# A change to a kernel

A Trainium2 kernel in raw Bass. Each change is traced through the code before it is run; then its result is given, and at the end why.

## The inputs

From the reference program:

~~~python
kernel_name = 'mk_conv_seq_d2_conv_nchw512_d00502'
_drawn_inputs = setup_inputs
def setup_inputs(seed: int = 0):
    np.random.seed(seed)
    _w = jnp.asarray
    def _rec_inputs():
        import jax
        import jax.numpy as jnp
        _gk = jax.random.key(seed)
        x = -9.26e-05 + 0.9999 * jax.random.normal(jax.random.fold_in(_gk, 1), (8, 512, 96, 96), jnp.float32)
        return x
    x = _rec_inputs()
    def _L0_conv_setup():
        import jax, jax.numpy as jnp
        import numpy as np
        N, C, H, W = (8, 512, 96, 96)
        CQK = C // 8
        NEG = -1e+30
        key = jax.random.key(seed)
        ks = jax.random.split(key, 8)
        s = 0.02
        return {'x': jax.random.normal(ks[0], (N, C, H, W), dtype=jnp.float32), 'wq': jax.random.normal(ks[1], (CQK, C), dtype=jnp.float32) * s, 'bq': jax.random.normal(ks[2], (CQK,), dtype=jnp.float32) * s, 'wk': jax.random.normal(ks[3], (CQK, C), dtype=jnp.float32) * s, 'bk': jax.random.normal(ks[4], (CQK,), dtype=jnp.float32) * s, 'wv': jax.random.normal(ks[5], (C, C), dtype=jnp.float32) * s, 'bv': jax.random.normal(ks[6], (C,), dtype=jnp.float32) * s, 'gamma': jnp.float32(0.5)}
    _L0_conv_all = _L0_conv_setup()
    _L0_conv_in = {k: v for k, v in _L0_conv_all.items() if k in ('wq', 'bq', 'wk', 'bk', 'wv', 'bv', 'gamma', )}
    del _L0_conv_all
    def _L1_conv_setup():
        import jax, jax.numpy as jnp
        import numpy as np
        import jax.scipy.linalg as jsl
        EPS = 0.001
        GROUP_SIZE = 16
        key = jax.random.key(seed)
        x = jax.random.normal(key, (32, 512, 56, 56), dtype=jnp.float32)
        return {'x': x}
    _L1_conv_all = _L1_conv_setup()
    _L1_conv_in = {k: v for k, v in _L1_conv_all.items() if k in ()}
    del _L1_conv_all
    return {
        "x": x,
        "L0_conv_wq": _L0_conv_in["wq"],
        "L0_conv_bq": _L0_conv_in["bq"],
        "L0_conv_wk": _L0_conv_in["wk"],
        "L0_conv_bk": _L0_conv_in["bk"],
        "L0_conv_wv": _L0_conv_in["wv"],
        "L0_conv_bv": _L0_conv_in["bv"],
        "L0_conv_gamma": _L0_conv_in["gamma"],
    }
def setup_inputs(seed=0):
    import zlib
    import numpy as np
    out = dict(_drawn_inputs(seed))
    spreads = {}
    factors = {'L0_conv_bq': 8.0, 'L0_conv_bk': 8.0, 'L0_conv_bv': 8.0}
    for name, (base, spread) in spreads.items():
        noise = np.random.default_rng([zlib.crc32(name.encode()), seed]).standard_normal(out[name].shape)
        drawn = base * np.exp(spread * noise) if base else spread * noise
        out[name] = jnp.asarray(drawn.astype(out[name].dtype))
    for name, factor in factors.items():
        out[name] = (out[name] * factor).astype(out[name].dtype)
    return out
~~~

## The kernel

This version passes the check below. Parts that the changes do not touch are left out, as marked.

~~~python
from contextlib import ExitStack
import numpy as np
import concourse.bass as bass
from concourse import mybir
def criss_cross_whitening_kernel(nc, x, wq_t, bq, wk_t, bk, wv_t, bv, gamma, out):
    F32 = mybir.dt.float32
    F16 = mybir.dt.float16
    F32R = mybir.dt.float32r
    ALU = mybir.AluOpType
    ACT = mybir.ActivationFunctionType
    AX = mybir.AxisListType
    N, C, H, W = x.shape
    P = 128
    HW = H * W
    D = wq_t.shape[1]
    KC = C // P
    TP = 256
    NT = HW // TP
    SUB = TP // P
    TQ = 384
    NQ = HW // TQ
    QS = 6
    R = 8
    NG = H // R
    LS = 128
    RT = 4
    NTR = 2 * H // RT
    TB = 512
    NB = HW // TB
    SB = TB // P
    GS, EPS = 16, 0.001
    GROUPS = C // GS
    BPC = P // GS
    GC = 2 * P + 2
    HALF_TOP = 2.0 ** 15
    ATT_UP = 2.0 ** 14
    QP = 6
    PX = HW // QP
    assert NG % QP == 0 and NG // 4 == 3 and NG % 6 == 0 and NQ % QS == 0 and NB % 3 == 0 and NG % 3 == 0
    assert H == W and NT % 6 == 0 and NB % 2 == 0 and NG % 4 == 0 and H % R == 0 and KC % 2 == 0
    PAIR_A = NT
    EARLY = {25: ((0, 0), (0, 1)), 26: ((0, 2), (0, 3)), 27: ((0, 4), (0, 5)), 28: ((0, 6), (0, 7)), 29: ((0, 8),),
             30: ((1, 0), (1, 1)), 31: ((1, 2), (1, 3)), 32: ((1, 4), (1, 5)), 33: ((0, 9), (1, 6)), 34: ((1, 7),)}
    EARLY_GROUPS = [group for t in sorted(EARLY) for group in EARLY[t]]
    NE = len(EARLY_GROUPS)
    GROUPS_LEFT = [(1, 8), (1, 9), (0, 10), (1, 10), (0, 11), (1, 11)]
    GROUPS_LEFT += [(cc, a) for cc in range(2) for a in range(NG, 2 * NG)]
    GROUPS_LEFT += [(cc, a) for cc in range(2, KC) for a in range(2 * NG)]
    NA = len(GROUPS_LEFT)
    DONE = [max(k for k, (c, a) in enumerate(GROUPS_LEFT) if c == cc) + 1 for cc in range(KC)]
    assert sorted(EARLY_GROUPS + GROUPS_LEFT) == [(cc, a) for cc in range(KC) for a in range(2 * NG)]
    PAIR_USES = PAIR_A + NA
    PAIR_READY = NA
    LINES = 2 * NG
    BANK_G = NTR
    BANK_USES = BANK_G + KC * NB
    UNITS = SUB * NT
    E_FIRST = 2
    C_SPLIT = E_FIRST + QP - 2
    C_FIRST = C_SPLIT + QP
    S_TILE = C_FIRST + QP + 2
    F_TILE = S_TILE + 2
    T_FIRST = F_TILE + 1
    TPT = 4
    X_AHEAD = 2
    R_LOAD = S_TILE
    R_BIAS = R_LOAD + 3
    Y_PIECE = 3 * TB
    YP = HW // Y_PIECE
    VS = 6
    TURNS = {DONE[0] + 1 + b // 2: ((0, b - b % 2), (0, b - b % 2 + 1)) for b in range(NB)}
    PRODUCTS = {k + 2: blocks for k, blocks in TURNS.items()}
    for cc in range(1, KC - 1):
        TURNS.update({DONE[cc] + 1 + b: ((cc, b),) for b in range(NB)})
        PRODUCTS.update({DONE[cc] + 4 + b: ((cc, b),) for b in range(NB)})
    RES = {k + 1 + VS: (blocks[0][0] + 2, p) for p in range(YP) for k, blocks in TURNS.items()
# ... lines 77 to 79 left out
    BIASED = KC * YP
    def first_group(t):
        if E_FIRST <= t < E_FIRST + QP:
            return (t - E_FIRST) * 2
        if C_FIRST <= t < C_FIRST + QP:
            return NG + (t - C_FIRST) * 2
        return None
    SMALL = 6
    CHAIN0 = 5
    BOUNDS = 14
    x_px = x.rearrange("n (k p) h w -> n p k (h w)", p=P)
    out_px = out.rearrange("n (k p) h w -> n k p (h w)", p=P)
    v_dram = nc.dram_tensor("v_dram", [N, KC, HW, 2, P], F16)
    y_dram = nc.dram_tensor("y_dram", [N, KC, P, HW], F32)
    v_rows = v_dram[:, :, :, :, :].rearrange("n k (y x) h c -> n k x y (h c)", x=W)
    v_cols = v_dram[:, :, :, :, :].rearrange("n k (y x) h c -> n k y x (h c)", x=W)
    v_tile = v_dram[:, :, :, :, :].rearrange("n k (q s) h c -> n q k (s h c)", s=SUB)
    gram_dram = nc.dram_tensor("gram_dram", [C, GC], F32)
    wmat_dram = nc.dram_tensor("wmat_dram", [GROUPS, GS, GS], F32)
    wbias_dram = nc.dram_tensor("wbias_dram", [GROUPS, GS], F32)
    ctx = ExitStack()
    with ctx:
        def sb(name, shape):
            return ctx.enter_context(nc.sbuf_tensor(name, shape, F32))
        def sem(name):
            return ctx.enter_context(nc.semaphore(name))
        qk = sb("qk", [P, 2, HW])
        att = sb("att", [P, 2, HW])
        wqk = sb("wqk", [P, KC, 2 * D])
        wv_hi = ctx.enter_context(nc.sbuf_tensor("wv_hi", [P, KC, C], F32R))
        wv_lo = ctx.enter_context(nc.sbuf_tensor("wv_lo", [P, KC, C], F32R))
        xt = sb("xt", [P, 2, KC, TP])
        xs = ctx.enter_context(nc.sbuf_tensor("xs", [P, 2, 2, KC, P], F32R))
        vbuf = ctx.enter_context(nc.sbuf_tensor("vbuf", [P, 2 * R * 2 * P], F16))
        ytr = ctx.enter_context(nc.sbuf_tensor("ytr", [P, 2, SB, GC], F16))
        vearly = ctx.enter_context(nc.sbuf_tensor("vearly", [P, R * 2 * P], F16))
        vin_early = [ytr[:, :, :, 0:2 * P].rearrange("p u s c -> p (u s) c"), vearly[:, :].rearrange("p (r c) -> p r c", r=R)]
        pbuf = sb("pbuf", [P, 2 * RT * H])
        pstage = pbuf[0:H, :].rearrange("p (v r i) -> p v r i", v=2, r=RT)
        ytr_slots = [ytr[:, 0, :, :], ytr[:, 1, :, :],
                     pbuf[:, :].bitcast(F16)[:, 0:SB * GC].rearrange("p (s c) -> p s c", s=SB)]
        xmax = sb("xmax", [P, NQ])
        ones_row = sb("ones_row", [1, P])
        ident = sb("ident", [P, P])
        off_diag = sb("off_diag", [H, H])
        stat = sb("stat", [P, 10, H])
        gram_sb = sb("gram_sb", [P, KC, GC])
        cst = sb("cst", [P, 26])
        vout = vbuf[:, :].rearrange("p (u k s h c) -> p u k s h c", u=2, k=KC, s=SUB, h=2)
        xt_halves = xt[:, :, :, :].bitcast(F16).rearrange("p u k t -> p u (k t)")
        xs_halves = xs[:, :, :, :, :].bitcast(F16).rearrange("p u h k c -> p u (h k c)")
        vbuf_halves = vbuf[:, :].rearrange("p (u c) -> p u c", u=2)
        vin = [place[:, u, :].rearrange("p (r c) -> p r c", r=R) for place in (xt_halves, xs_halves, vbuf_halves) for u in range(2)]
# ... lines 133 to 143 left out
        def row_piece(part, i):
            return part[:, i * PX:(i + 1) * PX]
        def col_piece(part, i):
            return part[:, i * R * H:(i + 1) * R * H].rearrange("p (l j) -> p l j", j=H)
        def qk_line(part, l):
            return part[0:D, l * H:(l + 1) * H]
        att_lines = att[0:H, :, :].rearrange("p o (l i) -> p (o l) i", i=H)
        att_parts = att[0:H, :, :].bitcast(F16).rearrange("p o (l h i) -> p (o l) h i", h=2, i=H)
        att4 = att[0:H, :, :].rearrange("p o (l i) -> p o l i", i=H)
        acc4 = qk[:, :, :].rearrange("p u (y x) -> p u y x", x=W)
        max_r, sum_r, max_c, sum_c, joint, fac_ct, fac_r, fac_c = (stat[0:H, i, :] for i in range(8))
        factor = stat[0:H, 6:8, :].rearrange("p o l -> p (o l)")
        shifted = stat[0:H, 8:10, :]
        bias_qk, gam = cst[:, 0:1], cst[:, 1:2]
# ... lines 158 to 162 left out
        pair = ctx.enter_context(nc.psum_tensor("pair", [P, 2, 2, 512], F32))
        bank = ctx.enter_context(nc.psum_tensor("bank", [P, 2, 512], F32))
        misc = ctx.enter_context(nc.psum_tensor("misc", [P, 2, 512], F32))
        gram_ps, stat_ps = misc[:, 0, :], misc[:, 1, :]
        def as_lines(two_banks):
            return two_banks.rearrange("p b (r i) -> p (b r) i", i=LS)[:, :, 0:H]
        agg_lines = [as_lines(pair[:, v, :, :]) for v in range(2)]
        e_lines = [as_lines(bank[:, :, :]), as_lines(misc[:, :, :])]
        early_lines = as_lines(misc[:, :, :])
# ... lines 172 to 180 left out
        xs_lo = sem("xs_lo")
        unit_read = sem("unit_read")
        pair_ready = sem("pair_ready")
        pair_free = sem("pair_free")
# ... lines 185 to 193 left out
        bank_free = sem("bank_free")
# ... lines 195 to 201 left out
        biased = sem("biased")
        v_stored = [sem(f"v_stored{u}") for u in range(2)]
        v_loaded = [sem(f"v_loaded{u}") for u in range(VS)]
        early_loaded = [sem(f"early_loaded{u}") for u in range(2)]
        early_ready = sem("early_ready")
        early_free = sem("early_free")
        group_max = sem("group_max")
        exp_done = sem("exp_done")
        masked = sem("masked")
        sums_done = sem("sums_done")
        stat_t = sem("stat_t")
        shift_done = sem("shift_done")
        shift_exp = sem("shift_exp")
        chain = sem("chain")
        factors = sem("factors")
        staged = sem("staged")
        acc_loaded = [[sem(f"acc_loaded{u}_{p}") for p in range(YP)] for u in range(2)]
        y_stored = [[sem(f"y_stored{u}_{p}") for p in range(YP)] for u in range(2)]
        ytr_free = [sem(f"ytr_free{u}") for u in range(3)]
        gram_added = sem("gram_added")
        gram_out = sem("gram_out")
# ... lines 223 to 233 left out
        FT = 2304
        FN = HW // FT
        FB = 384
        HFB = FT // FB // 2
        TPN = KC * FN
        FS = 4
        KEPT = 2 * FN
        TILES = N * KC * FN
# ... lines 242 to 262 left out
        def place(i):
            if i < KEPT:
                return N - 1, KC - 2 + i // FN, i % FN
            return (i - KEPT) // TPN, (i - KEPT) % TPN // FN, i % FN
        block = ctx.enter_context(nc.Block())
        @block.sync
        def _(sp):
# ... lines 270 to 277 left out
            for n in range(0, N):
                def load_x(t):
                    sp.dma_start(xt[:, t % 2, :, :], x_px[n, :, :, t * TP:(t + 1) * TP]).then_inc(x_loaded[t % 2], 16)
# ... lines 281 to 292 left out
                def load_residual(cc, p):
                    if cc < 2:
                        sp.wait_ge(lines_ready, n * LINES + LINES)
                    else:
                        sp.wait_ge(bank_ready, n * BANK_USES + (BANK_G + (cc - 2) * NB + p * 3 + 5))
                        sp.wait_ge(y_stored[cc % 2][p], n * (KC // 2 * 16) + 32)
                    sp.dma_start(qk[:, cc % 2, p * Y_PIECE:(p + 1) * Y_PIECE],
                                 x_px[n, :, cc, p * Y_PIECE:(p + 1) * Y_PIECE]).then_inc(acc_loaded[cc % 2][p], 16)
                def wait_rows_stored(g):
                    for u in range(2):
                        last = (3 * g + 2 - u) // 2
                        sp.wait_ge(v_stored[u], n * (8 * NT) + (last * 16 + 32))
                def load_early(j):
                    cc, g = EARLY_GROUPS[j]
                    if j >= 2:
                        sp.wait_ge(early_ready, n * NE + (j - 1))
                    wait_rows_stored(g)
                    sp.dma_start(vin_early[j % 2][0:H, :, :], v_rows[n, cc, :, g * R:(g + 1) * R, :]).then_inc(early_loaded[j % 2], 16)
                for t in range(X_AHEAD, NT):
                    sp.wait_ge(xs_lo, n * UNITS + (t - 1) * SUB)
                    load_x(t)
                    if 0 <= t - R_LOAD < 2 * YP:
                        load_residual(*divmod(t - R_LOAD, YP))
                    for group in EARLY.get(t - 1, ()):
                        load_early(EARLY_GROUPS.index(group))
                def load_v(k):
                    cc, a = GROUPS_LEFT[k]
                    o, g = divmod(a, NG)
                    if k >= VS:
                        sp.wait_ge(pair_ready, n * PAIR_READY + (k - VS + 1))
                    elif k == 2:
                        sp.wait_ge(unit_read, n * UNITS + (UNITS + 4))
                        wait_rows_stored(g)
                    elif k == 4:
                        for u in range(2):
                            sp.wait_ge(v_stored[u], n * (8 * NT) + (8 * NT + 16))
                    lines = (v_rows, v_cols)[o][n, cc, :, g * R:(g + 1) * R, :]
                    sp.dma_start(vin[k % VS][0:H, :, :], lines).then_inc(v_loaded[k % VS], 16)
                sp.wait_ge(xs_lo, n * UNITS + UNITS)
                for u in range(2):
                    sp.wait_ge(v_stored[u], n * (8 * NT) + (15 * 16 + 16))
                for k in range(NA):
                    load_v(k)
                    if k in RES:
                        load_residual(*RES[k])
            def load_y(n, cc, f):
                sp.dma_start(fy[:, f, :], y_dram[n, cc, :, f * FT:(f + 1) * FT]).then_inc(fy_loaded[f], 16)
# ... lines 340 to 374 left out
            for u in range(FS):
                sp.wait_ge(out_stored[u], 16 * TILES // FS + 16)
        @block.gpsimd
        def _(pool):
            pool.memset(ident[:, :], 1.0).then_inc(consts_made, 1)
            pool.memset(gram_sb[:, :, :], 0.0).then_inc(consts_made, 1)
            pool.memset(ones_sq, 1.0).then_inc(consts_made, 1)
            pool.memset(ones_row[:, :], 1.0).then_inc(consts_made, 1)
            pool.memset(off_diag[:, :], 1.0).then_inc(consts_made, 1)
            pool.wait_ge(consts_made, 5)
            pool.affine_select(out=ident[:, :], in_=ident[:, :], compare_op=ALU.is_equal, fill=0.0, base=0,
                               pattern=[[-1, P]], channel_multiplier=1).then_inc(consts_made, 1)
            pool.affine_select(out=off_diag[:, :], in_=off_diag[:, :], compare_op=ALU.not_equal, fill=0.0, base=0,
                               pattern=[[-1, H]], channel_multiplier=1).then_inc(consts_made, 1)
            pool.wait_ge(consts_made, 7)
            for n in range(0, N):
                def low_part(t, q):
                    pool.wait_ge(xs_hi, n * UNITS + t * SUB + (q + 1))
                    pool.tensor_tensor(xs[:, q, 1, :, :], xt[:, t % 2, :, q::SUB], xs[:, q, 0, :, :].bitcast(F32),
                                       ALU.subtract).then_inc(xs_lo, 1)
                def mask(g):
                    pool.wait_ge(exp_done, n * LINES + (NG + g + 1))
                    cols = att4[:, 1, g * R:(g + 1) * R, :]
                    pool.tensor_tensor(cols, cols, off_diag[:, :].unsqueeze(1).broadcast_to([H, R, H]), ALU.mult).then_inc(masked, 1)
                def stage(i):
                    if i < 2:
                        pool.wait_ge(factors, n * 2 + 2)
                    else:
                        pool.wait_ge(bank_ready, n * BANK_USES + (i - 1 + 2))
                    l = i * RT
                    pool.tensor_tensor(pstage[:, i % 2, :, :], att_lines[:, l:l + RT, :],
                                       factor[:, l:l + RT].unsqueeze(2).broadcast_to([H, RT, H]),
                                       ALU.mult).then_inc(staged, 1)
                for q in range(SUB):
                    low_part(0, q)
                for t in range(NT):
                    e, late = first_group(t), first_group(t - 1)
                    i = (t - T_FIRST) * TPT
                    if late is not None and late >= NG:
                        mask(late + 1 - NG)
                    if t + 1 < NT:
                        low_part(t + 1, 0)
                    for v in (2, 3):
                        if 0 <= i and i + v < NTR:
                            stage(i + v)
                    if e is not None and e >= NG:
                        mask(e - NG)
                    if t + 1 < NT:
                        low_part(t + 1, 1)
                    if t == F_TILE:
                        stage(0)
                        stage(1)
                    for v in (4, 5):
                        if 0 <= i and i + v < NTR:
                            stage(i + v)
        @block.scalar
        def _(act):
            act.sem_inc(qk_free, 2)
            for u in range(2):
                act.sem_inc(v_stored[u], 16)
                for p in range(YP):
                    act.sem_inc(y_stored[u][p], 16)
# ... lines 437 to 444 left out
            for n in range(0, N):
                def high_part(t, q):
                    act.wait_ge(x_loaded[t % 2], n * (NT * 8) + (t // 2 + 1) * 16)
                    act.wait_ge(unit_read, n * UNITS + t * SUB + (q + 3))
                    nc.scalar.copy(xs[:, q, 0, :, :], xt[:, t % 2, :, q::SUB]).then_inc(xs_hi, 1)
                def values_high(t):
                    u = t % 2
                    act.wait_ge(unit_read, n * UNITS + t * SUB + (SUB + 4))
                    act.wait_ge(v_stored[u], n * (8 * NT) + t // 2 * 16 + 16)
                    nc.scalar.activation(vout[:, u, :, :, 0, :].rearrange("p k s c -> p s k c"),
                                         pair[:, u, :, :].rearrange("p s (k c) -> p s k c", c=P),
                                         ACT.Identity, scale=v_up).then_inc(v_high, 1)
                def store_v(t):
                    act.wait_ge(pair_free, n * PAIR_USES + (t + 3))
                    act.dma_start(v_tile[n, t * P:(t + 1) * P, :, :],
                                  vout[:, t % 2, :, :, :, :].rearrange("p k s h c -> p k (s h c)")).then_inc(v_stored[t % 2], 16)
                def exponentials(e):
                    act.wait_ge(line_free, n * LINES + (e + 3))
                    flat = att[0:H, :, :].rearrange("p o i -> p (o i)")[:, e * R * H:(e + 1) * R * H]
                    nc.scalar.activation(flat, flat, ACT.Exp, scale=e_down[0:H, :]).then_inc(exp_done, 1)
                def turned_high(i):
                    act.wait_ge(bank_ready, n * BANK_USES + (i + 3))
                    nc.scalar.activation(att_parts[:, i * RT:(i + 1) * RT, 0, :],
                                         bank[0:H, i % 2, 0:RT * H].rearrange("p (r i) -> p r i", i=H),
                                         ACT.Copy, scale=ATT_UP).then_inc(bank_high, 1)
                def add_bias(cc, p):
                    act.wait_ge(acc_loaded[cc % 2][p], n * (KC // 2 * 16) + (cc // 2 * 16 + 16))
                    piece = qk[:, cc % 2, p * Y_PIECE:(p + 1) * Y_PIECE]
                    nc.scalar.activation(piece, piece, ACT.Identity, bias=out_bias[:, cc:cc + 1]).then_inc(biased, 1)
                for a, b in ((0, NQ // 2 - 3), (NQ // 2 - 3, NQ // 2)):
# ... lines 475 to 483 left out
                def qk_part(i):
                    nc.scalar.activation(row_piece(qk_hi, i), row_piece(qk_raw, i), ACT.Identity, scale=qk_up).then_inc(qk_high, 1)
                def qk_col_part(g):
                    act.wait_ge(lines_ready, n * LINES + (g + 1))
                    nc.scalar.activation(col_piece(qk_hi, g), raw_cols[:, g * R:(g + 1) * R, :],
                                         ACT.Identity, scale=qk_up).then_inc(qk_high, 1)
                def move(i, part, moved):
                    act.dma_start(moved[0:D, i * PX:(i + 1) * PX], part[D:2 * D, i * PX:(i + 1) * PX]).then_inc(keys_moved[i], 16)
                def move_high(i, o=0):
                    act.wait_ge(qk_high, n * (QP + NG) + (QP + 2 * i + 2 if o else i + 1))
                    move(i, qk_hi, k_hi)
                def move_low(i, o=0):
                    act.wait_ge(qk_low, n * (QP + NG) + (QP + 2 * i + 2 if o else i + 1))
                    move(i, qk_lo, k_lo)
                for u in range(2):
# ... lines 499 to 560 left out
                for cc in range(KC):
                    cu = cc % 2
                    for p in range(YP):
# ... lines 564 to 567 left out
                        for u in range(3):
                            act.wait_ge(bank_ready, n * BANK_USES + (BANK_G + cc * NB + p * 3 + u + 3))
                            act.wait_ge(ytr_free[u], n * (KC * NB // 3) + (cc * NB // 3 + p + 1))
                            nc.scalar.activation(ytr_slots[u][:, :, 0:P], turn_ps[u].rearrange("p (s c) -> p s c", c=P),
                                                 ACT.Copy, scale=y_up).then_inc(bank_high, 1)
# ... lines 573 to 586 left out
            def finish_act(before, u, i, n, cc, f):
                act.wait_ge(out_stored[u], before * (16 // FS) + (i // FS + 1) * 16)
                for b in range(HFB):
                    act.wait_ge(fin_ready[0], before * HFB + (i * HFB + b + 1))
                    nc.scalar.activation(fo[:, u, 2 * b * FB:(2 * b + 1) * FB], bank[:, (i * HFB + b) % 2, 0:FB],
                                         ACT.Identity, bias=wbias[:, cc:cc + 1]).then_inc(fin_free[0], 1)
                for e in range(2):
                    act.wait_ge(fin_free[e], before * HFB + ((i + 1) * HFB + 2))
                act.dma_start(out_px[n, cc, :, f * FT:(f + 1) * FT], fo[:, u, :]).then_inc(out_stored[u], 16)
# ... lines 596 to 603 left out
        def _(dve):
# ... lines 605 to 611 left out
            def link(ins):
                steps[0] += 1
                ins.then_inc(chain, 1)
                dve.wait_ge(chain, steps[0])
# ... lines 616 to 621 left out
            dve.wait_ge(weights_hi, 1)
            nc.vector.tensor_tensor(wv_lo[:, :, :], wv_gam, wv_hi[:, :, :].bitcast(F32), ALU.subtract).then_inc(weights_lo, 1)
            dve.wait_ge(norm_ready, 1)
            link(nc.vector.tensor_reduce(w_norm, stat_ps[:, 0:C], AX.X, ALU.max))
# ... lines 626 to 628 left out
            for n in range(0, N):
                def values_low(t):
                    u = t % 2
                    dve.wait_ge(v_high, n * NT + t + 1)
                    for q in range(SUB):
                        last = nc.vector.scalar_tensor_tensor(
                            vout[:, u, :, q, 1, :], pair[:, u, q, :].rearrange("p (k c) -> p k c", c=P), v_up,
                            vout[:, u, :, q, 0, :], ALU.mult, ALU.subtract)
                    last.then_inc(pair_free, 1)
                def line_max(e):
                    o, g = divmod(e, NG)
                    mx = max_r if o == 0 else max_c
                    dve.wait_ge(lines_ready, n * LINES + (e + 1))
                    nc.vector.tensor_reduce(mx[:, g * R:(g + 1) * R], e_lines[e % 2][0:H], AX.X, ALU.max).then_inc(group_max, 1)
                def line_minus(e):
                    o, g = divmod(e, NG)
                    mx = max_r if o == 0 else max_c
                    dve.wait_ge(group_max, n * LINES + (e + 1))
                    nc.vector.tensor_tensor(att4[:, o, g * R:(g + 1) * R, :], e_lines[e % 2][0:H],
                                            mx[:, g * R:(g + 1) * R].unsqueeze(2).broadcast_to([H, R, H]),
                                            ALU.subtract).then_inc(line_free, 1)
                def line_sum(e):
                    o, g = divmod(e, NG)
                    if o == 0:
                        dve.wait_ge(exp_done, n * LINES + (e + 1))
                    else:
                        dve.wait_ge(masked, n * NG + (g + 1))
                    nc.vector.tensor_reduce((sum_r, sum_c)[o][:, g * R:(g + 1) * R], att4[:, o, g * R:(g + 1) * R, :],
                                            AX.X, ALU.add).then_inc(sums_done, 1)
                def qk_rest(i):
                    dve.wait_ge(qk_high, n * (QP + NG) + (i + 1))
                    nc.vector.scalar_tensor_tensor(row_piece(qk_lo, i), row_piece(qk_raw, i), qk_up,
                                                   row_piece(qk_hi, i), ALU.mult, ALU.subtract).then_inc(qk_low, 1)
                def qk_col_rest(g):
                    dve.wait_ge(qk_high, n * (QP + NG) + (QP + g + 1))
                    nc.vector.scalar_tensor_tensor(col_piece(qk_lo, g), raw_cols[:, g * R:(g + 1) * R, :], qk_up,
                                                   col_piece(qk_hi, g), ALU.mult, ALU.subtract).then_inc(qk_low, 1)
                def accumulate_early(j):
                    cc, g = EARLY_GROUPS[j]
                    dve.wait_ge(biased, n * BIASED + (cc * YP + g * YP // NG + 1))
                    dve.wait_ge(early_ready, n * NE + (j + 1))
                    dst = acc4[:, cc, g * R:(g + 1) * R, :]
                    nc.vector.scalar_tensor_tensor(dst, early_lines, v_down, dst, ALU.mult, ALU.add).then_inc(early_free, 1)
                def accumulate(k):
                    cc, a = GROUPS_LEFT[k]
                    cu = cc % 2
                    o, g = divmod(a, NG)
                    if o == 0:
                        dve.wait_ge(biased, n * BIASED + (cc * YP + g * YP // NG + 1))
                    elif g == 0:
                        dve.wait_ge(pair_free, n * PAIR_USES + (PAIR_A + 2 + k))
                    dve.wait_ge(pair_ready, n * PAIR_READY + (k + 1))
                    l = g * R
                    dst = acc4[:, cu, l:l + R, :] if o == 0 else acc4[:, cu, :, l:l + R]
                    part = agg_lines[k % 2] if o == 0 else agg_lines[k % 2].rearrange("p r y -> p y r")
                    nc.vector.scalar_tensor_tensor(dst, part, v_down, dst, ALU.mult, ALU.add).then_inc(pair_free, 1)
                def turned_low(i):
                    dve.wait_ge(bank_high, n * BANK_USES + (i + 1))
                    nc.vector.scalar_tensor_tensor(
                        att_parts[:, i * RT:(i + 1) * RT, 1, :], bank[0:H, i % 2, 0:RT * H].rearrange("p (r i) -> p r i", i=H), ATT_UP,
                        att_parts[:, i * RT:(i + 1) * RT, 0, :], ALU.mult, ALU.subtract).then_inc(bank_free, 1)
                def small(k, ins, base):
                    ins.then_inc(chain, 1)
                    dve.wait_ge(chain, n * (SMALL + BOUNDS) + (CHAIN0 + base + k))
                for j in range(0, NQ // QS):
                    for u in range(QS):
                        dve.wait_ge(xq_loaded[u], n * (NQ // QS * 16) + j * 16 + 16)
# ... lines 696 to 724 left out
                for t in range(E_FIRST, NT):
# ... lines 726 to 745 left out
                    if t == S_TILE:
                        dve.wait_ge(stat_t, n * 2 + 1)
                        small(1, nc.vector.tensor_tensor(joint, max_r, max_ct, ALU.max), BOUNDS)
                        nc.vector.tensor_tensor(shifted[:, 0, :], max_r, joint, ALU.subtract).then_inc(shift_done, 1)
                        nc.vector.tensor_tensor(shifted[:, 1, :], max_ct, joint, ALU.subtract).then_inc(shift_done, 1)
                        dve.wait_ge(shift_exp, n + 1)
                        nc.vector.tensor_tensor(fac_r, sum_r, shifted[:, 0, :], ALU.mult).then_inc(chain, 1)
# ... lines 753 to 772 left out
                def y_low(cc, b):
                    dve.wait_ge(bank_high, n * BANK_USES + (BANK_G + cc * NB + b + 1))
                    nc.vector.scalar_tensor_tensor(ytr_slots[b % 3][:, :, P:2 * P], turn_ps[b % 3].rearrange("p (s c) -> p s c", c=P),
                                                   y_up, ytr_slots[b % 3][:, :, 0:P], ALU.mult, ALU.subtract).then_inc(bank_free, 1)
                def gram_add(cc):
                    dve.wait_ge(ytr_free[2], n * (KC * NB // 3) + ((cc + 1) * NB // 3 + 1))
                    nc.vector.scalar_tensor_tensor(gram_sb[:, cc, 2 * P:GC], gram_ps[:, 2 * P:GC], y_down,
                                                   gram_sb[:, cc, 2 * P:GC], ALU.mult, ALU.add)
                    nc.vector.scalar_tensor_tensor(gram_sb[:, cc, 0:2 * P], gram_ps[:, 0:2 * P], y_down2,
                                                   gram_sb[:, cc, 0:2 * P], ALU.mult, ALU.add).then_inc(gram_added, 1)
# ... lines 783 to 792 left out
            INV = 1.0 / (N * HW)
# ... lines 794 to 825 left out
            def finish_dve(before, u, i, cc):
                dve.wait_ge(out_stored[u], before * (16 // FS) + (i // FS + 1) * 16)
                for b in range(HFB):
                    dve.wait_ge(fin_ready[1], before * HFB + (i * HFB + b + 1))
                    nc.vector.tensor_scalar(fo[:, u, (2 * b + 1) * FB:(2 * b + 2) * FB], pair[:, (i * HFB + b) % 2, 0, 0:FB],
                                            wbias[:, cc:cc + 1], None, ALU.add).then_inc(fin_free[1], 1)
# ... lines 832 to 839 left out
        def _(pe):
# ... lines 841 to 852 left out
            last = nc.tensor.matmul(gram_ps[:, 2 * D:2 * D + 1], ones_sq, bqk_abs, start=True, stop=True)
            last.then_inc(norm_ready, 1)
            for n in range(0, N):
                def project_v(t, q):
                    if q == 0:
                        pe.wait_ge(pair_free, n * PAIR_USES + (t + 1))
                    pe.wait_ge(xs_lo, n * UNITS + t * SUB + (q + 1))
                    terms = [(xs[:, q, a, k, :], w[:, k, :]) for k in range(KC)
                             for a, w in ((1, wv_hi), (0, wv_lo), (0, wv_hi))]
                    for i, (lhs, rhs) in enumerate(terms):
                        last = nc.tensor.matmul(pair[:, t % 2, q, :], lhs, rhs, start=i == 0, stop=i == len(terms) - 1)
                    last.then_inc(unit_read, 1)
                def energies(e):
                    o, g = divmod(e, NG)
                    if e % SUB == 0:
                        pe.wait_ge(qk_low, n * (QP + NG) + (QP + g + 2 if o else e // SUB + 1))
                        pe.wait_ge(keys_moved[g // SUB], n * 64 + (o * 32 + 32))
                    if e == 1:
                        pe.wait_ge(gram_added, n * KC + 1)
                    pe.wait_ge(line_free, n * LINES + (e + 1))
                    for r in range(R):
                        l = g * R + r
                        parts = ((qk_lo, k_hi), (qk_hi, k_lo), (qk_hi, k_hi))
                        for i, (q, k) in enumerate(parts):
                            last = nc.tensor.matmul(e_lines[e % 2][0:H, r, :], qk_line(q, l), qk_line(k, l), start=i == 0, stop=i == 2)
                    last.then_inc(lines_ready, 1)
                def turn_attention(i):
                    pe.wait_ge(staged, n * NTR + (i + 1))
                    pe.wait_ge(bank_free, n * BANK_USES + (i + 1))
                    for r in range(RT):
                        last = nc.tensor.transpose(bank[0:H, i % 2, r * H:(r + 1) * H], pstage[:, i % 2, r, :], ident[0:H, 0:H])
                    last.then_inc(bank_ready, 1)
                def project_qk(t, u, load):
                    pe.wait_ge(xq_loaded[u], n * (NQ // QS * 16) + load * 16)
                    pe.wait_ge(bank_free, n * BANK_USES + 2)
                    pe.wait_ge(qk_free, n * NQ + t + 1)
                    for k in range(KC):
                        last = nc.tensor.matmul(bank[:, u % 2, 0:TQ], wqk[:, k, :], xq[:, u, k, :], start=k == 0, stop=k == KC - 1)
                    last.then_inc(qk_ready, 1)
                for j in range(0, NQ // QS - 1):
                    for u in range(QS):
                        project_qk(j * QS + u, u, j + 1)
                for t in range(NQ - QS, NQ):
                    if t == NQ - 2:
                        pe.wait_ge(bound_m, n * 2 + 1)
                        nc.tensor.transpose(stat_ps[0:1, 0:P], x_col, ident[:, :]).then_inc(bound_t, 1)
                    if t == NQ - 1:
                        pe.wait_ge(bound_m, n * 2 + 2)
                        nc.tensor.matmul(stat_ps[:, P:P + 1], ones_row[:, :], x_top[0:1, :], start=True, stop=True).then_inc(bound_t, 1)
                    project_qk(t, t % QS, NQ // QS)
                pe.wait_ge(qk_free, n * NQ + (NQ + 2))
                def aggregate_early(j):
                    cc, g = EARLY_GROUPS[j]
                    pe.wait_ge(bank_free, n * BANK_USES + (g * R // RT + R // RT + 2))
                    pe.wait_ge(early_loaded[j % 2], n * (NE // 2 * 16) + (j // 2 + 1) * 16)
                    pe.wait_ge(early_free, n * NE + (j + 1))
                    for r in range(R):
                        for i, (vh, ah) in enumerate(((1, 0), (0, 1), (0, 0))):
                            last = nc.tensor.matmul(early_lines[:, r, :], vin_early[j % 2][0:H, r, vh * P:(vh + 1) * P],
                                                    att_parts[:, g * R + r, ah, :], start=i == 0, stop=i == 2)
                    last.then_inc(early_ready, 1)
                for t in range(NT):
                    e = first_group(t)
                    i = (t - T_FIRST) * TPT
                    if e is not None:
                        energies(e)
# ... lines 919 to 927 left out
                    if t == S_TILE - 1:
                        pe.wait_ge(sums_done, n * LINES + LINES)
                        nc.tensor.transpose(stat_ps[0:H, 0:H], max_c, ident[0:H, 0:H])
                        nc.tensor.transpose(stat_ps[0:H, H:2 * H], sum_c, ident[0:H, 0:H]).then_inc(stat_t, 1)
                    if t == F_TILE - 1:
                        pe.wait_ge(chain, n * (SMALL + BOUNDS) + (CHAIN0 + BOUNDS + 6))
                        nc.tensor.transpose(stat_ps[0:H, 2 * H:3 * H], fac_ct, ident[0:H, 0:H]).then_inc(stat_t, 1)
                def aggregate(k):
                    cc, a = GROUPS_LEFT[k]
                    v = k % VS
                    if k == 0:
                        pe.wait_ge(bank_free, n * BANK_USES + (BANK_G + 2))
                    pe.wait_ge(v_loaded[v], n * (NA // VS * 16) + (k // VS + 1) * 16)
                    pe.wait_ge(pair_free, n * PAIR_USES + (PAIR_A + k + 1))
                    for r in range(R):
                        for i, (vh, ah) in enumerate(((1, 0), (0, 1), (0, 0))):
                            last = nc.tensor.matmul(agg_lines[k % 2][:, r, :],
                                                    vin[v][0:H, r, vh * P:(vh + 1) * P],
                                                    att_parts[:, a * R + r, ah, :], start=i == 0, stop=i == 2)
                    last.then_inc(pair_ready, 1)
                def turn(cc, b):
                    if b == 0:
                        pe.wait_ge(pair_free, n * PAIR_USES + (PAIR_A + 2 + DONE[cc]))
                    pe.wait_ge(bank_free, n * BANK_USES + (BANK_G + cc * NB + max(b, 2)))
                    for s in range(SB):
                        last = nc.tensor.transpose(turn_ps[b % 3][:, s * P:(s + 1) * P],
                                                   qk[:, cc % 2, (b * SB + s) * P:(b * SB + s + 1) * P], ident[:, :])
                    last.then_inc(bank_ready, 1)
                def products(cc, b):
                    if b == 0:
                        pe.wait_ge(gram_added, n * KC + (cc + 1))
                    pe.wait_ge(bank_free, n * BANK_USES + (BANK_G + cc * NB + b + 3))
                    for s in range(SB):
                        nc.tensor.matmul(gram_ps[:, 0:GC], ytr_slots[b % 3][:, s, 0:P], ytr_slots[b % 3][:, s, :],
                                         start=b == 0 and s == 0, stop=False, skip_group_check=True)
                        last = nc.tensor.matmul(gram_ps[:, 2 * P:GC], ytr_slots[b % 3][:, s, P:2 * P], ytr_slots[b % 3][:, s, 2 * P:GC],
                                                start=False, stop=b == NB - 1 and s == SB - 1, skip_group_check=True)
                    last.then_inc(ytr_free[b % 3], 1)
                for k in range(NA):
                    aggregate(k)
# ... lines 968 to 982 left out
            def finish(before, i, cc, src):
                for b in range(HFB):
                    for e, dst in enumerate((bank[:, (i * HFB + b) % 2, 0:FB], pair[:, (i * HFB + b) % 2, 0, 0:FB])):
                        pe.wait_ge(fin_free[e], before * HFB + (i * HFB + b + 1))
                        nc.tensor.matmul(dst, wmat[:, cc, :], src[:, (2 * b + e) * FB:(2 * b + e + 1) * FB],
                                         start=True, stop=True).then_inc(fin_ready[e], 1)
            def finish_loaded(before, i, cc, f):
                pe.wait_ge(fy_loaded[f], before * (16 // FS) + ((i - KEPT) // FS + 1) * 16)
                finish(before, i, cc, fy[:, f, :])
# ... lines 992 to 1000 left out
def kernel(**inputs):
# ... lines 1002 to 1014 left out
    args = [nc.dram_tensor(name, a.shape, mybir.dt.from_np(a.dtype), kind="ExternalInput").ap()
            for name, a in arrays.items()]
    out = nc.dram_tensor("out", arrays["x"].shape, mybir.dt.float32, kind="ExternalOutput")
# ... lines 1018 to 1021 left out
~~~

## The check

Each version is built for the chip and then run in the instruction-level simulator with its race detector on. The run must end, and the outputs must be finite and agree with the reference within bounds. A version can fail by a data race, a semaphore race, a deadlock, NaN or inf, wrong values, a read of memory that it has not written, or a refusal by the build. The simulator fills memory that was never written with NaN and refuses most reads of bytes that still belong to an earlier tile.

## Change 1, to the kernel above

~~~diff
--- before.py
+++ after.py
@@ -40,15 +40,21 @@
     assert H == W and NT % 6 == 0 and NB % 2 == 0 and NG % 4 == 0 and H % R == 0 and KC % 2 == 0
     PAIR_A = NT
     EARLY = {25: ((0, 0), (0, 1)), 26: ((0, 2), (0, 3)), 27: ((0, 4), (0, 5)), 28: ((0, 6), (0, 7)), 29: ((0, 8),),
-             30: ((1, 0), (1, 1)), 31: ((1, 2), (1, 3)), 32: ((1, 4), (1, 5)), 33: ((0, 9), (1, 6)), 34: ((1, 7),)}
+             30: ((1, 1), (1, 0)), 31: ((1, 3), (1, 2)), 32: ((1, 5), (1, 4)), 33: ((0, 9), (1, 6)), 34: ((1, 7),)}
     EARLY_GROUPS = [group for t in sorted(EARLY) for group in EARLY[t]]
     NE = len(EARLY_GROUPS)
-    GROUPS_LEFT = [(1, 8), (1, 9), (0, 10), (1, 10), (0, 11), (1, 11)]
+    GROUPS_LEFT = [(1, 8), (1, 9), (0, 10), (0, 11), (1, 10), (1, 11)]
     GROUPS_LEFT += [(cc, a) for cc in range(2) for a in range(NG, 2 * NG)]
     GROUPS_LEFT += [(cc, a) for cc in range(2, KC) for a in range(2 * NG)]
     NA = len(GROUPS_LEFT)
     DONE = [max(k for k, (c, a) in enumerate(GROUPS_LEFT) if c == cc) + 1 for cc in range(KC)]
     assert sorted(EARLY_GROUPS + GROUPS_LEFT) == [(cc, a) for cc in range(KC) for a in range(2 * NG)]
+    assert all(j % 2 == a % 2 for groups in (EARLY_GROUPS, GROUPS_LEFT) for j, (_, a) in enumerate(groups))
+    GAP = P - H
+    def filled(a):
+        return slice(GAP, P) if a % 2 else slice(0, H)
+    def spanned(a):
+        return slice(0, P) if a % 2 else slice(0, H)
     PAIR_USES = PAIR_A + NA
     PAIR_READY = NA
     LINES = 2 * NG
@@ -114,8 +120,9 @@
         ytr = ctx.enter_context(nc.sbuf_tensor("ytr", [P, 2, SB, GC], F16))
         vearly = ctx.enter_context(nc.sbuf_tensor("vearly", [P, R * 2 * P], F16))
         vin_early = [ytr[:, :, :, 0:2 * P].rearrange("p u s c -> p (u s) c"), vearly[:, :].rearrange("p (r c) -> p r c", r=R)]
-        pbuf = sb("pbuf", [P, 2 * RT * H])
+        pbuf = sb("pbuf", [P, 2 * RT * P])
         pstage = pbuf[0:H, :].rearrange("p (v r i) -> p v r i", v=2, r=RT)
+        gaps = pstage[:, :, :, 0:GAP]
         ytr_slots = [ytr[:, 0, :, :], ytr[:, 1, :, :],
                      pbuf[:, :].bitcast(F16)[:, 0:SB * GC].rearrange("p (s c) -> p s c", s=SB)]
         xmax = sb("xmax", [P, NQ])
@@ -148,7 +155,7 @@
         def qk_line(part, l):
             return part[0:D, l * H:(l + 1) * H]
         att_lines = att[0:H, :, :].rearrange("p o (l i) -> p (o l) i", i=H)
-        att_parts = att[0:H, :, :].bitcast(F16).rearrange("p o (l h i) -> p (o l) h i", h=2, i=H)
+        att_parts = att[:, :, :].bitcast(F16).rearrange("p o (l h i) -> p (o l) h i", h=2, i=H)
         att4 = att[0:H, :, :].rearrange("p o (l i) -> p o l i", i=H)
         acc4 = qk[:, :, :].rearrange("p u (y x) -> p u y x", x=W)
         max_r, sum_r, max_c, sum_c, joint, fac_ct, fac_r, fac_c = (stat[0:H, i, :] for i in range(8))
@@ -209,6 +216,7 @@
         exp_done = sem("exp_done")
         masked = sem("masked")
         sums_done = sem("sums_done")
+        slot_gaps = sem("slot_gaps")
         stat_t = sem("stat_t")
         shift_done = sem("shift_done")
         shift_exp = sem("shift_exp")
@@ -307,7 +315,7 @@
                     if j >= 2:
                         sp.wait_ge(early_ready, n * NE + (j - 1))
                     wait_rows_stored(g)
-                    sp.dma_start(vin_early[j % 2][0:H, :, :], v_rows[n, cc, :, g * R:(g + 1) * R, :]).then_inc(early_loaded[j % 2], 16)
+                    sp.dma_start(vin_early[j % 2][filled(g), :, :], v_rows[n, cc, :, g * R:(g + 1) * R, :]).then_inc(early_loaded[j % 2], 16)
                 for t in range(X_AHEAD, NT):
                     sp.wait_ge(xs_lo, n * UNITS + (t - 1) * SUB)
                     load_x(t)
@@ -327,7 +335,7 @@
                         for u in range(2):
                             sp.wait_ge(v_stored[u], n * (8 * NT) + (8 * NT + 16))
                     lines = (v_rows, v_cols)[o][n, cc, :, g * R:(g + 1) * R, :]
-                    sp.dma_start(vin[k % VS][0:H, :, :], lines).then_inc(v_loaded[k % VS], 16)
+                    sp.dma_start(vin[k % VS][filled(a), :, :], lines).then_inc(v_loaded[k % VS], 16)
                 sp.wait_ge(xs_lo, n * UNITS + UNITS)
                 for u in range(2):
                     sp.wait_ge(v_stored[u], n * (8 * NT) + (15 * 16 + 16))
@@ -378,6 +386,7 @@
         def _(pool):
             pool.memset(ident[:, :], 1.0).then_inc(consts_made, 1)
             pool.memset(gram_sb[:, :, :], 0.0).then_inc(consts_made, 1)
+            pool.memset(vin_early[1][0:GAP, :, :], 0.0)
             pool.memset(ones_sq, 1.0).then_inc(consts_made, 1)
             pool.memset(ones_row[:, :], 1.0).then_inc(consts_made, 1)
             pool.memset(off_diag[:, :], 1.0).then_inc(consts_made, 1)
@@ -402,9 +411,11 @@
                     else:
                         pool.wait_ge(bank_ready, n * BANK_USES + (i - 1 + 2))
                     l = i * RT
-                    pool.tensor_tensor(pstage[:, i % 2, :, :], att_lines[:, l:l + RT, :],
+                    pool.tensor_tensor(pstage[:, i % 2, :, GAP:P], att_lines[:, l:l + RT, :],
                                        factor[:, l:l + RT].unsqueeze(2).broadcast_to([H, RT, H]),
                                        ALU.mult).then_inc(staged, 1)
+                pool.wait_ge(ytr_free[2], n * (KC * NB // 3) + 1)
+                pool.memset(gaps, 0.0)
                 for q in range(SUB):
                     low_part(0, q)
                 for t in range(NT):
@@ -427,6 +438,12 @@
                     for v in (4, 5):
                         if 0 <= i and i + v < NTR:
                             stage(i + v)
+                pool.wait_ge(xs_lo, n * UNITS + UNITS)
+                pool.memset(vin[1][0:GAP, :, :], 0.0).then_inc(slot_gaps, 1)
+                pool.wait_ge(unit_read, n * UNITS + (UNITS + 4))
+                pool.memset(vin[3][0:GAP, :, :], 0.0).then_inc(slot_gaps, 1)
+                pool.wait_ge(v_stored[1], n * (8 * NT) + (8 * NT + 16))
+                pool.memset(vin[5][0:GAP, :, :], 0.0).then_inc(slot_gaps, 1)
         @block.scalar
         def _(act):
             act.sem_inc(qk_free, 2)
@@ -464,8 +481,9 @@
                     nc.scalar.activation(flat, flat, ACT.Exp, scale=e_down[0:H, :]).then_inc(exp_done, 1)
                 def turned_high(i):
                     act.wait_ge(bank_ready, n * BANK_USES + (i + 3))
-                    nc.scalar.activation(att_parts[:, i * RT:(i + 1) * RT, 0, :],
-                                         bank[0:H, i % 2, 0:RT * H].rearrange("p (r i) -> p r i", i=H),
+                    side = spanned(i * RT // R)
+                    nc.scalar.activation(att_parts[side, i * RT:(i + 1) * RT, 0, :],
+                                         bank[side, i % 2, 0:RT * H].rearrange("p (r i) -> p r i", i=H),
                                          ACT.Copy, scale=ATT_UP).then_inc(bank_high, 1)
                 def add_bias(cc, p):
                     act.wait_ge(acc_loaded[cc % 2][p], n * (KC // 2 * 16) + (cc // 2 * 16 + 16))
@@ -684,9 +702,10 @@
                     nc.vector.scalar_tensor_tensor(dst, part, v_down, dst, ALU.mult, ALU.add).then_inc(pair_free, 1)
                 def turned_low(i):
                     dve.wait_ge(bank_high, n * BANK_USES + (i + 1))
+                    side = spanned(i * RT // R)
                     nc.vector.scalar_tensor_tensor(
-                        att_parts[:, i * RT:(i + 1) * RT, 1, :], bank[0:H, i % 2, 0:RT * H].rearrange("p (r i) -> p r i", i=H), ATT_UP,
-                        att_parts[:, i * RT:(i + 1) * RT, 0, :], ALU.mult, ALU.subtract).then_inc(bank_free, 1)
+                        att_parts[side, i * RT:(i + 1) * RT, 1, :], bank[side, i % 2, 0:RT * H].rearrange("p (r i) -> p r i", i=H), ATT_UP,
+                        att_parts[side, i * RT:(i + 1) * RT, 0, :], ALU.mult, ALU.subtract).then_inc(bank_free, 1)
                 def small(k, ins, base):
                     ins.then_inc(chain, 1)
                     dve.wait_ge(chain, n * (SMALL + BOUNDS) + (CHAIN0 + base + k))
@@ -877,10 +896,12 @@
                             last = nc.tensor.matmul(e_lines[e % 2][0:H, r, :], qk_line(q, l), qk_line(k, l), start=i == 0, stop=i == 2)
                     last.then_inc(lines_ready, 1)
                 def turn_attention(i):
+                    g = i * RT // R
                     pe.wait_ge(staged, n * NTR + (i + 1))
                     pe.wait_ge(bank_free, n * BANK_USES + (i + 1))
                     for r in range(RT):
-                        last = nc.tensor.transpose(bank[0:H, i % 2, r * H:(r + 1) * H], pstage[:, i % 2, r, :], ident[0:H, 0:H])
+                        last = nc.tensor.transpose(bank[spanned(g), i % 2, r * H:(r + 1) * H],
+                                                   pstage[:, i % 2, r, 0 if g % 2 else GAP:P], ident[0:H, 0:H])
                     last.then_inc(bank_ready, 1)
                 def project_qk(t, u, load):
                     pe.wait_ge(xq_loaded[u], n * (NQ // QS * 16) + load * 16)
@@ -908,8 +929,8 @@
                     pe.wait_ge(early_free, n * NE + (j + 1))
                     for r in range(R):
                         for i, (vh, ah) in enumerate(((1, 0), (0, 1), (0, 0))):
-                            last = nc.tensor.matmul(early_lines[:, r, :], vin_early[j % 2][0:H, r, vh * P:(vh + 1) * P],
-                                                    att_parts[:, g * R + r, ah, :], start=i == 0, stop=i == 2)
+                            last = nc.tensor.matmul(early_lines[:, r, :], vin_early[j % 2][spanned(g), r, vh * P:(vh + 1) * P],
+                                                    att_parts[spanned(g), g * R + r, ah, :], start=i == 0, stop=i == 2)
                     last.then_inc(early_ready, 1)
                 for t in range(NT):
                     e = first_group(t)
@@ -937,13 +958,15 @@
                     v = k % VS
                     if k == 0:
                         pe.wait_ge(bank_free, n * BANK_USES + (BANK_G + 2))
+                    if k < VS and a % 2:
+                        pe.wait_ge(slot_gaps, n * (VS // 2) + (k // 2 + 1))
                     pe.wait_ge(v_loaded[v], n * (NA // VS * 16) + (k // VS + 1) * 16)
                     pe.wait_ge(pair_free, n * PAIR_USES + (PAIR_A + k + 1))
                     for r in range(R):
                         for i, (vh, ah) in enumerate(((1, 0), (0, 1), (0, 0))):
                             last = nc.tensor.matmul(agg_lines[k % 2][:, r, :],
-                                                    vin[v][0:H, r, vh * P:(vh + 1) * P],
-                                                    att_parts[:, a * R + r, ah, :], start=i == 0, stop=i == 2)
+                                                    vin[v][spanned(a), r, vh * P:(vh + 1) * P],
+                                                    att_parts[spanned(a), a * R + r, ah, :], start=i == 0, stop=i == 2)
                     last.then_inc(pair_ready, 1)
                 def turn(cc, b):
                     if b == 0:
~~~

### Trace

1. The diff, in order:
- `EARLY`: swaps cc=1 pairs at t=30, 31, 32. `GROUPS_LEFT`: indices 3 and 4 swap, so (0, 11) now comes before (1, 10).
- A parity assert, `GAP`, and the partition ranges `filled` and `spanned`.
- `pbuf` grows from 768 to 1024 floats per partition; `pstage` lines become 128 wide, with view `gaps`.
- `att_parts` covers 128 partitions instead of 96.
- New semaphore `slot_gaps`.
- `load_early` and `load_v` destinations use `filled(...)`.
- Pool: a memset of `vin_early[1][0:GAP]`, a per-image memset of `gaps` after a `ytr_free[2]` wait, `stage` writes `GAP:P`, and three tail memsets of `vin[1]`, `vin[3]`, `vin[5]`.
- `turned_high`, `turned_low`, `turn_attention`, `aggregate_early` and `aggregate` use `spanned`; `aggregate` waits on `slot_gaps`.

2. Constants: H=W=96, P=128, HW=9216, TP=256, NT=36, SUB=2, UNITS=72, R=8, NG=12, RT=4, VS=6, KC=4, GAP=32, NB=18, YP=6.

3. Parity assert. Early indices: (0,0)..(0,8) are j=0..8; (1,1) is 9, (1,0) 10, (1,3) 11, (1,2) 12, (1,5) 13, (1,4) 14, (0,9) 15, (1,6) 16, (1,7) 17. Each parity agrees. Left: (1,8) 0, (1,9) 1, (0,10) 2, (0,11) 3, (1,10) 4, (1,11) 5; (0,12) starts at 6, (1,12) at 18, (2,0) at 30, (3,0) at 54. All agree. The sorted set is unchanged. DONE[0] stays 18 and DONE[1] stays 30.

4. Do the swapped early groups need a later bias or a later row? For (1,1) and (1,0) the bias index `g * YP // NG` is 0 in both; for (1,3) and (1,2) it is 1; for (1,5) and (1,4) it is 2. `load_early` calls `wait_rows_stored(g)` for every group, so the row dependence travels with g. No trouble there.

5. Do the attention tiles line up with the values? An odd group transposes `pstage[:, i % 2, r, 0:P]`, 96 partitions by 128 columns, to `bank[0:128, ...]`; rows 0..31 come from the gap and 32..127 from the line. Values are loaded to partitions 32..127. The contraction over 128 has zeros on both sides in 0..31. An even group uses 96 of each. Both i of one group give the same g = i*4//8. Compute operands all start at partition 0; only DMA destinations start at 32. The output columns 4*96=384 fit one bank. Shapes are legal.

6. Are the gaps zero when read? `pool.memset(gaps, 0.0)` precedes every `stage` on the same Pool queue, and both cover partitions 0..95, so each Q7 core finishes its own share of the memset before its share of the stage, as the Trainium skill describes in the GPSIMD page. `staged` fires when all cores have finished, and PE waits on it. `ytr_slots[2]` covers floats 0..515 of `pbuf`, overlapping gaps, so re-zeroing is required each image; the wait `n * 24 + 1` on `ytr_free[2]` is exactly the end of image n-1's products in that slot (18*4/3 = 24 per image). At n=0 it asks for 1, which ACT's existing first wait also asks for. The place where the initial increment and the slot's columns 256..257 are written is left out.

7. `vin_early[1]` is `vearly`; odd j loads only partitions 32..127, so the zeros in 0..31 last. The memset carries no increment, but Pool's later `consts_made` and `staged` increments follow it on the same cores, and PE reaches `aggregate_early` through `turn_attention`. The Pool waits on 5 and 7 still count the same increments. That access is ordered.

8. Slot memsets. `vin[1]` is the second half of `xt`: after `xs_lo >= 72` (per image) tile 35 has been read by ACT and Pool. `vin[3]` is the second half of `xs`: the last PE read is covered by `unit_read >= UNITS + 4`, where `high_part` shows an offset of 4. `vin[5]` is the second half of `vbuf`: `v_stored[1] >= 36*8 + 16` means all 18 stores. Aggregates k=1, 3, 5 wait for 1, 2, 3 on `slot_gaps`, and n adds 3. Those memsets are on partitions 0..31, the loads on 32..127, so they are disjoint.

9. `att_parts` now writes partitions 96..127 of `att` for odd groups. What lives there may be defined in the left-out lines 133 to 143; this cannot be decided from the print.

10. The reordered `GROUPS_LEFT` against `load_v`. Its waits are keyed on k, not on the group:
`elif k == 2: sp.wait_ge(unit_read, ...); wait_rows_stored(g)` and `elif k == 4: ... sp.wait_ge(v_stored[u], n * (8 * NT) + (8 * NT + 16))`. For k=3 there is no wait. Formerly k=3 was (1,10), the same rows as k=2. Now k=3 is (0,11). Which tiles does it read?

11. Group g=11 is rows 88..95, pixels 88*96=8448 to 9215. At 256 pixels a tile that is tiles 33, 34 and 35. `load_v(3)` reads `v_rows[n, 0, :, 88:96, :]`, all of those pixels in `v_dram`.

12. What has SP waited for by then? Ahead of the loop: `v_stored[u] >= 15*16 + 16` = 256; the initial `act.sem_inc(v_stored[u], 16)` leaves 15 stores per side. At k=2, g=10: u=0 gives last=(32)//2=16, 16*16+32=288, 17 stores, tiles 0..32 even; u=1 gives last=31//2=15, 272, 16 stores, tiles up to 31. So tiles 33, 35 (u=1) and 34 (u=0) are not covered. Could `unit_read >= 76` cover them? It says only that PE has finished projecting tile 35. After that come `values_high`, `values_low` and the `store_v` DMA, none of which signal `unit_read`.

13. Could another edge do it? `xs_lo >= 72` is earlier still. Earlier `load_early` waits reach at most g=9, tile 29. `slot_gaps` is waited on by PE, not SP, and orders nothing before the load. `aggregate(3)` waits for `v_loaded[3]`, that is, after the read. The full `v_stored` wait comes at k=4, issued after the k=3 DMA. The writer is an ACT-queue DMA and the reader an SP-queue DMA; the Trainium skill's DMA page says only the completion semaphore orders a DMA that reads what another writes. So the read of DRAM is unordered with three writes, in every image.

14. Weighing. The unordered `v_dram` read of tiles 33..35 by the load at k=3 exists on every schedule. In each image those bytes were also never written before, so an early read might yield NaN or an unwritten-read complaint, but that depends on timing; the missing edge does not. The forecast is a data race in DRAM between `store_v(33..35)` and `load_v(3)`.

Verdict before the run: it fails with a data race (chance of passing: 4 in 100).

### Result

The version failed with a data race.

~~~text
RaceCondition: Single-core race (core 0)
READ(v_dram) without proper synchronization with prior op WRITE(v_dram) that updates v_stored1 to 288, but this READ only waited on v_stored1 >= 272. Both are SDMA packets (numbered per (queue, engine) ring, over the whole run, in the order their producers registered them): prior is packets on HWDGE queue of Activation (qActDynamicHW) engines 0,1,2,3,4,5,6,7,8,9,10,11,12,13,14,15 (#57 on engine 0); current is packets on HWDGE queue of SP (qSPDynamicHW) engines 0,1,2,3,4,5,6,7,8,9,10,11,12,13,14,15 (#101 on engine 0): different DMA queues, and nothing but a waited semaphore orders packets acros [cut]
Prior Instruction I-6632 : ACT DMACopy wait:S[pair_free]>=36 out=[dt.float16@v_dram_set+2162688:[[512, 128], [2359296, 4], [1, 512]]] in=[dt.float16@vbuf_set+2048:[[4096, 128], [512, 4], [1, 512]]] queue=qActDynamicHW mode=Copy oob_is_err=True cce_op=AluOpType.bypass single_packet=False ant_dge_precooked=True  update:S[v_stored1]+=16
Current Instruction I-299 :  SP DMACopy out=[dt.float16@xs_set+133120:[[4096, 96], [256, 8], [1, 256]]] in=[dt.float16@v_dram_set+2162688:[[256, 96], [24576, 8], [1, 256]]] queue=qSPDynamicHW mode=Copy oob_is_err=True cce_op=AluOpType.bypass single_packet=False ant_dge_precooked=True  update:S[v_loaded3]+=16
~~~

## Trying a fix

Step 12 found it. The prior write, v_dram offset 2162688 = 8448 * 256, is tile 33's store, raising v_stored1 to 288; load_v(3) has waited only to 272. SP needs the 304 wait one load sooner. Parity permits only (0, 11) or (1, 11) at k=3, so reordering cannot help.

~~~diff
--- before.py
+++ after.py
@@ -332,5 +332,5 @@
                         sp.wait_ge(unit_read, n * UNITS + (UNITS + 4))
                         wait_rows_stored(g)
-                    elif k == 4:
+                    elif k == 3:
                         for u in range(2):
                             sp.wait_ge(v_stored[u], n * (8 * NT) + (8 * NT + 16))
~~~

At k=3 SP now waits for both v_stored counts to reach 304 per image, so tiles 33 to 35 have landed; its queue order carries that wait to k=4 and k=5, which reuse vbuf. No store depends on load 3, so no deadlock arises. No count or space changes. The remaining risk is a race hidden behind this one, at the gap memsets or in partitions 96 to 127 of att, whose other users are partly left out. Chance of passing: 83 in 100.

The patched version passed the check.

The run confirms that the 304 wait ahead of load 3 closes the race in the simulator; the patched version was not run on a chip. It cures the fault and keeps the whole change, giving up only the overlap of load 3 with the last stores. The first try says that parity permits "only (0, 11) or (1, 11) at k=3". The assert checks `j % 2 == a % 2`, so (1, 9) would fit too. Among the first six groups the two of rows 88 to 95 would then take k=1 and k=5, and the one at k=1 would still come ahead of the full wait, so reordering these six does not help.

## Why change 1 failed

The deciding rule, in the Trainium skill's DMA page, is that only a waited completion semaphore orders a DMA that reads what another DMA wrote.

Before the change k=3 was (1, 10), covered by the wait at k=2, and rows 88 to 95 were first read at k=4, behind the full wait. A chip could read stale or unwritten values too (not run).

The trace in hindsight. The forecast was right. Steps 10 to 13 decided it: waits keyed on k, (0, 11) moved to k=3, and a store count that stops short of tiles 33, 34 and 35.

Step 9 rested on left-out lines about what shares partitions 96 to 127 of `att`, and step 6 left open the initial `ytr_free[2]` increment and columns 256 to 257. The patched version keeps all of those edits and passed, which settles these doubts for the simulator only.

To carry over. When a load list is reordered while its waits are chosen by list position, recompute for each moved entry which stores its rows need and which wait is already issued before it.
